# A change to a kernel

A Trainium2 kernel in raw Bass. Each change is traced through the code before it is run; then its result is given, and at the end why.

## The kernel

This version passes the check below. Parts that the changes do not touch are left out, as marked.

~~~python
import concourse.bass as bass
from concourse import mybir
from concourse.alu_op_type import AluOpType as ALU
from contextlib import ExitStack
import numpy as np
B, S, D = 16, 256, 256
H, HD = 16, 16
CTX = 77
E, TS, HID = 8, 128, 1024
SLOTS = E * TS
P = 128
NT = S // P
ND = D // P
G, R, Q, C = 4, 4, 4, 2
# ... lines 15 to 21 left out
BM, NMASK, EXPO, BQ, BK, BQ2, NCOLS = 0, 4, 5, 10, 14, 18, 22
ATTN_SCALE, XATTN_SCALE = 1.0 / 16.0, 1.0 / 4.0
PER = dict(
    x_in=16, ctx_in=16, mask_in=32, out=16,
# ... lines 26 to 36 stand in the diff
    d_ps=4, acc=4, rs_sum=1, rr=1, y=1,
)
WEIGHTS = ("wqk", "wv", "wq2", "w1", "w2")
PLAIN = ("wkv2", "wo", "wo2")
ORDER = dict(
    pe="""
# ... lines 43 to 48 left out
        m.combine.1 d.oproj2 c.shifted.2 m.dispatch.3 c.tr.0 m.outer.2.0 c.ob.0 c.scores.3 c.pv.2 m.slots.3 m.comb.2
        c.mt.3 m.outer.2.1 c.shifted.3 m.hidden.3.0 d.xt.3 m.combine.2 m.hidden.3.1 m.hidden.3.2 c.pv.3 m.hidden.3.3
# ... lines 51 to 61 stand in the diff
        m.cm.0 d.mask d.stats.2 m.edn.0 c.stats.1 d.kv c.xh.1 m.ds.0 d.xh.2 c.xt.1 m.row_max d.xt.2 l.cb.3 m.sl.0
        c.qd c.v c.kd d.mx2.0 m.hid.0.0 l.pr.3 m.hid.0.1 m.hid.0.2 d.sh2.0 m.cm.1 m.hid.0.3 l.acc.3 c.kl c.qs m.edn.1
        c.mx.0 m.ds.1 l.finish c.sh.0 m.sl.1 m.cb.0 d.mx2.1 m.hid.1.0 m.hid.1.1 m.pr.0 d.sh2.1 m.hid.1.2 m.cm.2
        m.hid.1.3 m.acc.0 m.keep m.edn.2 d.nrm2.0 m.ds.2 c.mx.1 m.cb.1 m.sl.2 c.sh.1 d.nrm2.1 m.pr.1 c.mx.2 m.hid.2.0
        m.hid.2.1 m.hid.2.2 m.cm.3 c.sh.2 m.acc.1 m.hid.2.3 m.edn.3 d.x2 d.stats.3 c.nrm.0 m.ds.3 c.mx.3 d.xh.3
# ... lines 67 to 87 stand in the diff
        m0.lt.1 m0.outer.0.0 m0.dispatch.1 m0.outer.0.1 c2.xt.1 m0.slots.1 m0.comb.0 c2.k c2.q m0.hidden.1.0
        m0.hidden.1.1 c2.v d1.xt.2 m0.hidden.1.2 m0.hidden.1.3 m0.combine.0 m0.lt.2 c2.scores.0 d1.q2 m0.outer.1.0
# ... lines 90 to 92 left out
        m0.outer.2.0 c2.scores.2 c2.pv.1 m0.slots.3 m0.comb.2 c2.mt.2 m0.outer.2.1 c2.shifted.2 c2.tr.0 m0.hidden.3.0
        d1.ob2.1 c2.scores.3 d1.oproj2 m0.hidden.3.1 c2.mt.3 m0.hidden.3.2 c2.pv.2 c2.shifted.3 m0.hidden.3.3 d1.xt.3
# ... lines 95 to 110 stand in the diff
        c0.stats.1 c0.xh.1 c0.xt.1 s0.lo.0 s0.columns s0.lo.1 c0.kd c0.qd c0.v c0.kl c0.qs c0.mx.0 c0.sh.0 c0.mx.1
        s0.gammas c0.sh.1 c0.mx.2 c0.sh.2 s0.se_lo.0.0 c0.nrm.0 c0.mx.3 c0.sh.3 s0.lo.2 s0.lo.3 d0.mask s0.se_lo.0.1
# ... lines 113 to 119 left out
        m0.acc.1 m0.hid.2.2 d1.nrm2.0 c2.mx.1 m0.edn.3 m0.hid.2.3 c2.sh.1 m0.ds.3 d1.nrm2.1 c2.mx.2 c2.sh.2 m0.cb.2
        m0.sl.3 c2.nrm.0 c2.mx.3 d1.x2 d1.stats.3 c2.sh.3 d1.xh.3 m0.hid.3.0 m0.hid.3.1 m0.pr.2 d1.xt.3 d1.xs
# ... lines 122 to 129 stand in the diff
FINISH = dict(
    pe="""
# ... lines 132 to 144 left out
        m-1.hidden.3.1 m-1.hidden.3.2 m-1.hidden.3.3 m-1.combine.2 m-1.outer.3.0 m-1.comb.3 m-1.outer.3.1
        m-1.combine.3
# ... lines 147 to 154 stand in the diff
        m-1.ge.0.2 m-1.ge.0.3 m-1.sl.1 m-1.ed.2 m-1.ec.0 m-1.ge.1.0 m-1.cb.0 m-1.pr.0 m-1.ge.1.1 m-1.ds.2 m-1.ge.1.2
# ... lines 156 to 158 left out
    dve="""
# ... lines 160 to 168 left out
        m-1.hid.2.0 m-1.hid.2.1 m-1.ds.3 m-1.cb.1 m-1.hid.2.2 m-1.pr.1 m-1.hid.2.3 m-1.sl.3 m-1.acc.1 m-1.hid.3.0
# ... lines 170 to 176 stand in the diff
    """,
)
MISC = """
    d.kv c.xt1 d.xt2 d.q2 d.mt2.0 c.mt.0 d.pv2.0 d.mt2.1 c.pv.0 d.tr2.0 d.pv2.1 d.ob2.0 c.mt.1 d.tr2.1 c.pv.1 d.ob2.1
    c.mt.2 d.oproj2 c.tr.0 c.ob.0 c.pv.2 c.mt.3 d.xt3 c.pv.3 c.tr.1 c.ob.1 c.oproj
""".split()
MISC_START = """
    c0.xt1 c0.mt.0 c0.pv.0 c0.mt.1 c0.pv.1 c0.mt.2 c0.tr.0 c0.ob.0 c0.pv.2 c0.mt.3 c0.pv.3 c0.tr.1 c0.ob.1 c0.oproj
    d0.kv d0.xt2 d0.q2 c1.xt1 d0.mt2.0 d0.pv2.0 d0.mt2.1 d0.tr2.0 d0.ob2.0 d0.pv2.1 d0.tr2.1 c1.mt.0 d0.ob2.1
    d0.oproj2 c1.pv.0 c1.mt.1 d0.xt3 c1.pv.1 c1.mt.2 c1.tr.0 c1.ob.0 c1.pv.2 c1.mt.3 d1.kv c1.pv.3 c1.tr.1 c1.ob.1
    c1.oproj c2.xt1 d1.xt2 d1.q2 c2.mt.0 d1.mt2.0 c2.pv.0 d1.pv2.0 d1.mt2.1 d1.tr2.0 d1.pv2.1 d1.ob2.0 c2.mt.1
    d1.tr2.1 c2.pv.1 c2.mt.2 c2.tr.0 d1.ob2.1 d1.oproj2 c2.mt.3 c2.pv.2 d1.xt3 c2.pv.3 c2.ob.0 c2.tr.1 c2.ob.1
    c2.oproj
""".split()
MISC_FINISH = """
    d-1.kv d-1.xt2 d-1.q2 d-1.mt2.0 d-1.pv2.0 d-1.mt2.1 d-1.tr2.0 d-1.ob2.0 d-1.pv2.1 d-1.tr2.1 d-1.ob2.1 d-1.oproj2
    d-1.xt3
""".split()
QUAD = """
    c.qkv d.oct.0 c.quad.0 d.oct.1 c.quad.1 c.quad.2 c.quad.3 d.logits
""".split()
QUAD_START = """
    c0.qkv c0.quad.0 c0.quad.1 c0.quad.2 c0.quad.3 d0.oct.0 d0.oct.1 c1.quad.0 c1.quad.1 d0.logits c1.quad.2
    c1.quad.3 c2.qkv c2.quad.0 d1.oct.0 d1.oct.1 c2.quad.1 c2.quad.2 c2.quad.3 d1.logits
""".split()
QUAD_FINISH = """
    d-1.oct.0 d-1.oct.1 d-1.logits
""".split()
RELEASE = {
    "d.xt2": ("xt2_lo", 1), "c.xt1": ("xt1_lo", 1), "d.xt3": ("xt3_lo", 1), "d.kv": ("v2_sb", 1), "d.q2": ("q2_sb", 1),
    "c.oproj": ("x1", 1), "d.oproj2": ("x2", 1), "c.qkv": ("v_sb", 1), "d.logits": ("lg_sb", 4),
}
for _k in range(2):
    RELEASE.update({f"d.mt2.{_k}": ("sh2", _k + 1), f"d.pv2.{_k}": ("xo2", _k + 1), f"d.tr2.{_k}": ("on2", _k + 1),
                    f"d.ob2.{_k}": ("od2", _k + 1), f"c.tr.{_k}": ("on", _k + 1), f"c.ob.{_k}": ("od", _k + 1),
                    f"d.oct.{_k}": ("ex2", _k + 1)})
for _k in range(4):
    RELEASE.update({f"c.mt.{_k}": ("sh", _k + 1), f"c.pv.{_k}": ("xo", _k + 1), f"c.quad.{_k}": ("ex", _k + 1)})
def users(ring, first, last):
    lead = dict(c=2, d=1)
    loop = [f"{name[0]}{b + lead[name[0]]}{name[1:]}" for b in range(1, B - 2) for name in ring]
    return first + loop + [f"{token[0]}{B - 1}{token[token.index('.'):]}" for token in last]
def user_before(ring, name, batch):
    order = MISC_USERS if ring is MISC else QUAD_USERS
    at = order.index(f"{name[0]}{batch}{name[1:]}")
    if at == 0:
        return None
    head, _, rest = order[at - 1].partition(".")
    return RELEASE[f"{head[0]}.{rest}"], int(head[1:])
MISC_USERS, QUAD_USERS = users(MISC, MISC_START, MISC_FINISH), users(QUAD, QUAD_START, QUAD_FINISH)
def run(steps, order, **batches):
    for entry in order.split():
        kind, name, *k = entry.split(".")
        steps[name](batches[kind], *(int(i) for i in k))
def run_list(steps, order):
    for entry in order.split():
        head, name, *k = entry.split(".")
        steps[name](int(head[1:]) % B, *(int(i) for i in k))
def program(engine, steps):
    run_list(steps, START[engine])
    for b in range(1, B - 2):
        run(steps, ORDER[engine], c=b + 2, d=b + 1, m=b, l=b - 1)
    run_list(steps, FINISH[engine])
def decoder_layer(nc, t_in, out):
    f32, f32r, i32 = mybir.dt.float32, mybir.dt.float32r, mybir.dt.int32
    ACT = mybir.ActivationFunctionType
    AX = mybir.AxisListType.X
    KB = 1024
    ctx = ExitStack()
    with ctx:
        base = [nc.sbuf_base + (-nc.sbuf_base) % 64]
        end = nc.sbuf_usable_end
        def region(nbytes):
            at = base[0]
            base[0] = at + nbytes + (-nbytes) % 32
            assert base[0] <= end, (base[0], end)
            return at
        def at(name, shape, dt, offset):
            return nc.alloc_sbuf_tensor_at(name, shape, dt, offset=offset)
        def sb(name, shape, dt=f32):
            return at(name, shape, dt, region(4 * int(np.prod(shape[1:]))))
# ... lines 258 to 295 left out
        q_d, qs = at("q_d", [P, Q, S], f32, r_qs), at("qs", [P, Q, S], f32r, r_qs)
        k_d, k_lo = at("k_d", [P, Q, S], f32, r_kl), at("k_lo", [P, Q, S], f32r, r_kl)
        k_hi = sb("k_hi", [P, Q, S], f32r)
        q_hi = at("q_hi", [P, Q, S], f32r, r_xa)
# ... lines 300 to 321 stand in the diff
        od2 = sb("od2", [P, C, S])
# ... lines 323 to 328 left out
        ones = sb("ones", [P, P], f32r)
        consts = sb("consts", [P, P + NCOLS])
        ident = consts[:, 0:P]
        cols = consts[:, P:P + NCOLS]
        biases = sb("biases", [P, 5 * D])
        bv, bo, bv2, bo2 = (biases[:, i * D:(i + 1) * D] for i in (0, 1, 3, 4))
# ... lines 335 to 341 stand in the diff
        st_d, mv_d = sb("st_d", [P, NT, 6]), sb("mv_d", [P, NT, 2])
# ... lines 343 to 367 left out
        ps = ctx.enter_context(nc.psum_tensor("ps", [P, 8, 512], f32))
# ... lines 369 to 374 left out
        def nth(name, b, k):
            return b * PER[name] + k
# ... lines 377 to 392 left out
        def _(pe):
# ... lines 394 to 403 left out
            def split(a, name):
                if not later(a):
                    pe.wait_ge(s["i_lo"], WEIGHTS.index(name) + 1)
# ... lines 407 to 431 left out
            def q_step(a):
# ... lines 433 to 439 left out
            def k_step(a):
# ... lines 441 to 450 left out
            def v_step(a):
# ... lines 452 to 456 left out
                last.then_inc(s["v_ps"], 1)
            def scores(a, n):
                quad_free(f"c.quad.{n}", a)
                if n == 0:
# ... lines 461 to 470 stand in the diff
                misc_free(f"c.mt.{n}", a)
                pe.wait_ge(s["md"], nth("md", a, n + 1))
# ... lines 473 to 475 left out
                last.then_inc(s["mt_ps"], 1)
# ... lines 477 to 491 stand in the diff
                misc_free(f"c.pv.{n}", a)
                pe.wait_ge(s["ex"], nth("ex", a, n + 1))
                if n == 0:
                    pe.wait_ge(s["v_sb"], nth("v_sb", a, 1))
# ... lines 496 to 500 left out
            def tr(a, c):
# ... lines 502 to 508 left out
            def ob(a, c):
# ... lines 510 to 515 left out
            def oproj(a):
# ... lines 517 to 524 left out
            def kv(a):
# ... lines 526 to 535 left out
            def q2_step(a):
# ... lines 537 to 544 left out
            def scores2(a, c):
                quad_free(f"d.oct.{c}", a)
                if c == 0:
                    pe.wait_ge(s["q2_sb"], nth("q2_sb", a, 1))
                    pe.wait_ge(s["km2"], nth("km2", a, 1))
                    pe.wait_ge(s["mk"], nth("mk", a, 3))
                for i in range(R):
# ... lines 552 to 583 stand in the diff
                pe.wait_ge(s["ex2"], nth("ex2", a, c + 1))
                if c == 0:
                    pe.wait_ge(s["v2_sb"], nth("v2_sb", a, 1))
# ... lines 587 to 591 left out
            def tr2(a, c):
# ... lines 593 to 599 left out
            def ob2(a, c):
# ... lines 601 to 606 left out
            def oproj2(a):
# ... lines 608 to 735 left out
            program("pe", dict(
                xt=xt, q=q_step, k=k_step, v=v_step, scores=scores, mt=mt, shifted=shifted, pv=pv, tr=tr, ob=ob, oproj=oproj,
                kv=kv, q2=q2_step, scores2=scores2, mt2=mt2, shifted2=shifted2, pv2=pv2, tr2=tr2, ob2=ob2, oproj2=oproj2,
                logits=logits, lt=lt, dispatch=dispatch, slots=slots, hidden=hidden, outer=outer, comb=comb,
                combine=combine, se_transp=se_transp, idle=idle))
        @block.scalar
        def _(act):
            def copy(o, i):
                return nc.scalar.activation(o, i, ACT.Copy)
            def halves(bank, rows=P):
                return ps[0:rows, bank, :].rearrange("p (k s) -> p k s", k=2)
# ... lines 747 to 751 left out
            def q_step(a):
# ... lines 753 to 757 left out
                for c in range(C):
                    last = nc.scalar.activation(q[:, c, :], ps[:, qkv_bank(a, 0), c * S:(c + 1) * S], ACT.Identity,
                                                scale=ATTN_SCALE, bias=bcol[:, 0, c:c + 1])
                last.then_inc(s["q_ev"], 1)
            def k_step(a):
                act.wait_ge(s["k_ps"], nth("k_ps", a, 1))
                if not later(a):
                    act.wait_ge(s["i_cols"], 1)
                for c in range(C):
                    last = nc.scalar.activation(k[:, c, :], ps[:, qkv_bank(a, 1), c * S:(c + 1) * S], ACT.Identity,
                                                bias=bcol[:, 1, c:c + 1])
                last.then_inc(s["k_ev"], 1)
# ... lines 770 to 782 stand in the diff
                    act.wait_ge(s["pv"], nth("pv", a, n))
                nc.scalar.activation(pt[:, :, :, :].rearrange("p i j s -> p i (j s)"), ps[:, 1:1 + R, :], ACT.Exp)\
                    .then_inc(s["ex"], 1)
            def xo_step(a, n):
                c, e = divmod(n, 2)
                act.wait_ge(s["pv"], nth("pv", a, n + 1))
                if c:
                    act.wait_ge(s["tr_ps"], nth("tr_ps", a, c))
                copy(xo[:, e, :], ps[:, 0, 0:S]).then_inc(s["xo"], 1)
            def od_step(a, c):
                act.wait_ge(s["ob_ps"], nth("ob_ps", a, c + 1))
                copy(od[:, c, :], ps[:, 0, 0:S]).then_inc(s["od"], 1)
            def q2_step(a):
                act.wait_ge(s["q2_ps"], nth("q2_ps", a, 1))
                for c in range(C):
# ... lines 798 to 806 stand in the diff
                    act.wait_ge(s["i_sps"], 2 * ND)
                if c:
                    act.wait_ge(s["pv2"], nth("pv2", a, c))
                nc.scalar.activation(pt2[:, :, :, :].rearrange("p i e s -> p i (e s)"), ps[0:CTX, 1:1 + R, :], ACT.Exp,
                                     bias=mkc[:, 0:1]).then_inc(s["ex2"], 1)
            def xo2_step(a, c):
                act.wait_ge(s["pv2"], nth("pv2", a, c + 1))
# ... lines 814 to 819 left out
            def logits(a, k):
# ... lines 821 to 825 left out
            def ed(b, c):
                act.wait_ge(s["cm"], nth("cm", b, c + 1))
                for e in range(2):
                    k = 2 * c + e
                    last = nc.scalar.activation(edt[:, e, :], ps[:, 6, e * S:(e + 1) * S], ACT.Exp,
                                                bias=cm[:, k:k + 1], accum_out=csum[:, k:k + 1])
                last.then_inc(s["ed"], 1)
            def ec(b, c):
# ... lines 834 to 862 left out
            def pr(b, c):
                act.wait_ge(s["pr_ps"], nth("pr_ps", b, c + 1))
                copy(pr_hi[:, :, :], halves(7)).then_inc(s["pr_hi"], 1)
            def cb(b, c):
# ... lines 867 to 874 left out
            def hi(_, n):
# ... lines 876 to 885 left out
            def se_squares(_):
# ... lines 887 to 890 left out
            def se_hi(_, dk, u):
                act.wait_ge(s["i_sps"], 2 * dk + u + 1)
                act.wait_ge(s["i_gxs"], 1)
# ... lines 894 to 900 stand in the diff
            V = nc.vector
            def minus(o, a, hi):
                return V.tensor_tensor(o, a, hi.bitcast(f32), ALU.subtract)
            def halves(bank, rows=P):
                return ps[0:rows, bank, :].rearrange("p (k s) -> p k s", k=2)
# ... lines 906 to 923 left out
            def xh_step(a, n):
# ... lines 925 to 929 left out
                scale = pw_n[:, 0, :]
                if n == 3:
# ... lines 932 to 941 left out
                    scale = sc3[:, 3, :]
# ... lines 943 to 954 left out
            def qd_step(a):
                dve.wait_ge(s["q_ev"], nth("q_ev", a, 1))
                if second_batch(a):
# ... lines 958 to 963 stand in the diff
            def kd_step(a):
                dve.wait_ge(s["k_ev"], nth("k_ev", a, 1))
                if second_batch(a):
# ... lines 967 to 974 stand in the diff
                    dve.wait_ge(s["i_vz"], 2)
                dve.wait_ge(s["v_ps"], nth("v_ps", a, 1))
                if second_batch(a):
                    dve.wait_ge(s["pv"], nth("pv", a - 1, Q))
                V.tensor_tensor(vz[:, :, :, 0:HD], ps[:, qkv_bank(a, 2), :].rearrange("p (t h d) -> p t h d", t=NT, h=H),
                                bv[:, :].rearrange("p (h d) -> p h d", h=H).unsqueeze(1).broadcast_to([P, NT, H, HD]),
                                ALU.add).then_inc(s["v_sb"], 1)
            def mx_step(a, n):
                dve.wait_ge(s["s_ps"], nth("s_ps", a, n + 1))
# ... lines 984 to 994 stand in the diff
                    dve.wait_ge(s["ob_ps"], nth("ob_ps", a, c))
                back = ps[:, 0, :].rearrange("p (e t i w) -> p e t i w", e=2, t=NT, i=R)
                V.reciprocal(rl[:, c, :, :, :], back[:, :, :, :, HD]).then_inc(s["rl"], 1)
                dve.wait_ge(s["rl"], nth("rl", a, c + 1))
# ... lines 999 to 1002 left out
            def x1_step(a):
                dve.wait_ge(s["o_ps"], nth("o_ps", a, 1))
                dve.wait_ge(s["x_bo"], nth("x_bo", a, 1))
                if later(a):
                    dve.wait_ge(s["x2"], nth("x2", a - 1, 1))
                V.tensor_tensor(x1[:, :, :], halves(0), x[:, :, :], ALU.add).then_inc(s["x1"], 1)
            def kv(a):
                dve.wait_ge(s["kv_ps"], nth("kv_ps", a, 1))
                if later(a):
# ... lines 1012 to 1018 stand in the diff
                                bv2[0:CTX, :].rearrange("p (h d) -> p h d", h=H), ALU.add).then_inc(s["v2_sb"], 1)
            def mask(a):
                dve.wait_ge(s["mask_in"], nth("mask_in", a, 32))
                if later(a):
                    dve.wait_ge(s["ex2"], nth("ex2", a - 1, C))
                V.tensor_scalar(mk_r[:, :, :], mk_i[:, :].unsqueeze(1).broadcast_to([P, 2 * NT, CTX]), 0.0, MASKED,
                                ALU.is_equal, ALU.mult).then_inc(s["mk"], 1)
                V.tensor_scalar(mkc[:, :], mkc_i[:, :], 0.0, -3.0e38, ALU.is_equal, ALU.mult).then_inc(s["mk"], 1)
                dve.wait_ge(s["mk"], nth("mk", a, 2))
# ... lines 1028 to 1042 stand in the diff
                    dve.wait_ge(s["ob2_ps"], nth("ob2_ps", a, c))
                back = ps[:, 0, :].rearrange("p (e t i w) -> p e t i w", e=2, t=NT, i=R)
                V.reciprocal(rl2[:, c, :, :, :], back[:, :, :, :, HD]).then_inc(s["rl2"], 1)
                dve.wait_ge(s["rl2"], nth("rl2", a, c + 1))
# ... lines 1047 to 1090 left out
            def hid(b, c, q):
# ... lines 1092 to 1094 left out
            def pr(b, c):
                dve.wait_ge(s["pr_hi"], nth("pr_hi", b, c + 1))
                minus(pr_lo[:, :, :], halves(7), pr_hi[:, :, :]).then_inc(s["pr_lo"], 1)
            def cb(b, c):
                dve.wait_ge(s["cb_hi"], nth("cb_hi", b, c + 1))
                hi, low = comb_tile(b)
# ... lines 1101 to 1120 left out
                last.then_inc(s["y"], 1)
# ... lines 1122 to 1129 stand in the diff
                    last = V.tensor_copy(bcol[own, :, :],
                                         braw[own, :].rearrange("p (b c u) -> p b c u", b=3, c=C)[:, :, :, u])
                last.then_inc(s["i_half"], 1)
                dve.wait_ge(s["i_half"], 2)
# ... lines 1134 to 1138 left out
            def lo(_, n):
# ... lines 1140 to 1166 left out
        def _(pool):
            Q_ = nc.gpsimd
            def power(o, i, col, w):
                return Q_.tensor_tensor(o, i, cols[:, col:col + 1].broadcast_to([P, w]), ALU.pow)
            def rstd(a, n):
# ... lines 1172 to 1174 left out
                Q_.tensor_tensor(pw_n[:, :, :].rearrange("p a b -> p (a b)")[:, 0:w],
                                 ve_n[:, :, :].rearrange("p a b -> p (a b)")[:, 0:w],
                                 cols[:, EXPO:EXPO + w], ALU.pow).then_inc(s[f"ln{n}_pw"], 1)
            def bias(a, n):
                o, row, signal = ((x, bo, "x_bo"), (x1, bo2, "x1_bo"))[n - 1]
                if not later(a):
                    pool.wait_ge(s["i_bias"], 16)
# ... lines 1182 to 1187 stand in the diff
                Q_.tensor_tensor(h_lo[:, part, :], h_f[:, part, :], h_hi[:, part, :].bitcast(f32), ALU.subtract)\
                    .then_inc(s["h_lo"], 1)
            Q_.memset(vz[:, :, :, :], 1.0).then_inc(s["i_vz"], 1)
            Q_.memset(v2z[:, :, :], 1.0).then_inc(s["i_vz"], 1)
            Q_.memset(ones_f[:, :], 1.0).then_inc(s["i_vz"], 1)
            Q_.memset(md[:, :, :, :], 0.0).then_inc(s["i_vz"], 1)
            Q_.memset(md2[:, :, :, :], 0.0).then_inc(s["i_vz"], 1)
            pool.wait_ge(s["i_const"], 16)
            def se_scale(_):
# ... lines 1197 to 1209 left out
            def lo(_, n):
                pool.wait_ge(s["i_hi"], n + 1)
                src, (hi, low) = once(WEIGHTS[n])
                for m in range(0, NM, 2):
# ... lines 1214 to 1220 stand in the diff
                return t[bass.ds(b, 1), :, :].rearrange("o (t p) d -> p (o t) d", p=P)
# ... lines 1222 to 1243 left out
            for u in range(2):
                for r in range(R):
                    at = HD * (R * u + r)
# ... lines 1247 to 1291 left out
    rows = _np.arange(P)
# ... lines 1293 to 1328 left out
~~~

## The check

Each version is built for the chip and then run in the instruction-level simulator with its race detector on. The run must end, and the outputs must be finite and agree with the reference within bounds. A version can fail by a data race, a semaphore race, a deadlock, NaN or inf, wrong values, a read of memory that it has not written, or a refusal by the build. The simulator fills memory that was never written with NaN and refuses most reads of bytes that still belong to an earlier tile.

## Change 1, to the kernel above

~~~diff
--- before.py
+++ after.py
@@ -26,11 +26,11 @@
     ln1_st=1, ln1_mv=1, ln1_ve=1, ln1_pw=1, ln1_xh=1, xt1_ps=1, xt1_hi=1, xt1_lo=1,
     ln2_st=1, ln2_mv=1, ln2_ve=1, ln2_pw=1, ln2_xh=1, xt2_ps=1, xt2_hi=1, xt2_lo=1,
     ln3_st=1, ln3_mv=1, ln3_ve=1, ln3_pw=1, ln3_sc=4, ln3_xh=1, xt3_ps=1, xt3_hi=1, xt3_lo=1,
-    x_bo=1, q_ps=1, q_ev=1, q_d=1, q_h=1, q_sb=1, k_ps=1, k_ev=1, k_d=1, k_h=1, k_lo=1, v_ps=1, v_sb=1,
-    s_ps=4, mx=4, md=4, mt_ps=4, mh=4, sh=4, st_ps=4, ex=4, pv=4, xo=4, tr_ps=2, rl=2, on=2, ob_ps=2, od=2,
+    x_bo=1, q_ps=1, q_ev=1, q_d=1, q_z=1, q_h=1, q_sb=1, k_ps=1, k_ev=1, k_d=1, k_h=1, k_m=1, k_lo=1, v_ps=1, v_sb=1,
+    s_ps=4, mx=4, md_hi=4, md=4, mt_ps=4, sh=4, st_ps=4, ex=4, pv=4, xo=4, tr_ps=2, rl=2, on=2, ob_ps=2, od=2,
     o_ps=1, x1=1, x1_bo=1,
-    kv_ps=1, km2=1, v2_sb=1, mk=3, q2_ps=1, q2_sb=1,
-    s2_ps=2, mx2=2, md2=2, mt2_ps=2, mh2=2, sh2=2, st2_ps=2, ex2=2, pv2=2, xo2=2, tr2_ps=2, rl2=2, on2=2, ob2_ps=2, od2=2,
+    kv_ps=1, km2=1, kms2=1, v2_sb=1, mk=3, q2_ps=1, q2_sb=1,
+    s2_ps=2, md2=2, mt2_ps=2, sh2=2, st2_ps=2, ex2=2, pv2=2, xo2=2, tr2_ps=2, rl2=2, on2=2, ob2_ps=2, od2=2,
     o2_ps=1, x2=1, xs_hi=1, xs_lo=1, lg_ps=4, lg_sb=4,
     res=1, rm=2, lt_ps=4, cm=4, ed=4, rc=4, edn=4, ds_ps=4, ds_hi=4, ds_lo=4, sl_ps=4, sl_hi=4, sl_lo=4,
     ec=4, cb_ps=4, cb_hi=4, cb_lo=4, h_ps=16, ge=16, h_hi=16, h_lo=16, pr_ps=4, pr_hi=4, pr_lo=4,
@@ -51,11 +51,11 @@
         d.logits.0 c.tr.1 d.logits.1 d.logits.2 c.ob.1 d.logits.3 c.oproj
     """,
     act="""
-        m.ed.0 m.ds.0 c.xt.1 m.sl.0 d.xt.2 l.pr.3 l.cb.3 c.k c.q d.q2 c.qh m.ge.0.0 c.kh m.ge.0.1 m.ge.0.2 d.mh2.0
-        m.ge.0.3 m.ed.1 d.ex2.0 m.ds.1 m.ec.0 c.mh.0 m.sl.1 m.cb.0 c.ex.0 m.ec.1 m.ge.1.0 d.xo2.0 m.ge.1.1 m.pr.0
-        m.ge.1.2 d.mh2.1 m.ge.1.3 m.ed.2 d.ex2.1 c.xo.0 m.ds.2 d.xo2.1 m.sl.2 d.od2.0 m.cb.1 c.mh.1 m.pr.1 c.ex.1
-        m.ge.2.0 m.ge.2.1 c.xo.1 d.od2.1 m.ge.2.2 m.ge.2.3 c.mh.2 m.ed.3 c.ex.2 m.ds.3 c.od.0 m.ec.2 c.xo.2 m.cb.2
-        m.sl.3 c.mh.3 m.pr.2 c.ex.3 d.xt.3 m.ge.3.0 m.ge.3.1 m.ge.3.2 c.xo.3 m.ge.3.3 m.ec.3 d.logits.0 d.logits.1
+        m.ed.0 m.ds.0 c.xt.1 m.sl.0 d.xt.2 l.pr.3 l.cb.3 c.k c.q d.q2 c.qh m.ge.0.0 c.kh m.ge.0.1 m.ge.0.2
+        m.ge.0.3 m.ed.1 d.ex2.0 m.ds.1 m.ec.0 m.sl.1 m.cb.0 c.ex.0 m.ec.1 m.ge.1.0 d.xo2.0 m.ge.1.1 m.pr.0
+        m.ge.1.2 m.ge.1.3 m.ed.2 d.ex2.1 c.xo.0 m.ds.2 d.xo2.1 m.sl.2 d.od2.0 m.cb.1 m.pr.1 c.ex.1
+        m.ge.2.0 m.ge.2.1 c.xo.1 d.od2.1 m.ge.2.2 m.ge.2.3 m.ed.3 c.ex.2 m.ds.3 c.od.0 m.ec.2 c.xo.2 m.cb.2
+        m.sl.3 m.pr.2 c.ex.3 d.xt.3 m.ge.3.0 m.ge.3.1 m.ge.3.2 c.xo.3 m.ge.3.3 m.ec.3 d.logits.0 d.logits.1
         d.logits.2 c.od.1 d.logits.3
     """,
     dve="""
@@ -67,21 +67,21 @@
         c.sh.3 m.cb.2 m.sl.3 m.pr.2 d.xt.3 m.acc.2 m.hid.3.0 m.hid.3.1 m.hid.3.2 c.nrm.1 d.xs m.hid.3.3 c.x1
     """,
     pool="""
-        c.rstd.1 d.rstd.2 c.bias.1 d.bias.2 m.hid.0.0 m.hid.0.1 m.hid.0.2 m.hid.0.3 m.hid.1.0 m.hid.1.1 m.hid.1.2
+        c.rstd.1 d.rstd.2 d.km c.bias.1 d.bias.2 m.hid.0.0 m.hid.0.1 m.hid.0.2 m.hid.0.3 m.hid.1.0 m.hid.1.1 m.hid.1.2
         m.hid.1.3 m.hid.2.0 m.hid.2.1 m.hid.2.2 m.hid.2.3 d.rstd.3 m.hid.3.0 m.hid.3.1 m.hid.3.2 m.hid.3.3
     """,
 )
 START = dict(
     pe="""
-        s0.idle.8 c0.xt.1 s0.idle.18 c0.k c0.q c0.v s0.idle.17 c0.scores.0 s0.idle.10 c0.mt.0 s0.idle.4 c0.shifted.0
-        s0.idle.7 c0.scores.1 c0.pv.0 s0.idle.6 c0.mt.1 s0.idle.4 c0.shifted.1 s0.idle.7 c0.scores.2 c0.pv.1
+        s0.idle.8 c0.xt.1 s0.idle.18 c0.k c0.q c0.v s0.idle.17 c0.scores.0 s0.idle.10 c0.mt.0 s0.idle.2 c0.shifted.0
+        s0.idle.7 c0.scores.1 c0.pv.0 s0.idle.6 c0.mt.1 s0.idle.2 c0.shifted.1 s0.idle.7 c0.scores.2 c0.pv.1
         s0.idle.6 c0.mt.2 s0.se_transp.0.0 s0.idle.2 c0.shifted.2 c0.tr.0 s0.idle.3 c0.ob.0 s0.idle.1 c0.scores.3
-        c0.pv.2 s0.se_transp.0.1 s0.idle.4 c0.mt.3 s0.idle.4 c0.shifted.3 s0.idle.8 c0.pv.3 s0.idle.2 c0.tr.1
+        c0.pv.2 s0.se_transp.0.1 s0.idle.4 c0.mt.3 s0.idle.2 c0.shifted.3 s0.idle.8 c0.pv.3 s0.idle.2 c0.tr.1
         s0.se_transp.1.0 s0.idle.2 c0.ob.1 s0.idle.2 c0.oproj s0.idle.3 d0.kv s0.se_transp.1.1 s0.idle.7 d0.xt.2
         s0.idle.5 d0.q2 s0.idle.3 c1.xt.1 d0.scores2.0 s0.idle.1 c1.k d0.mt2.0 c1.q d0.shifted2.0 c1.v s1.idle.2
-        d0.scores2.1 d0.pv2.0 s1.idle.3 d0.mt2.1 s1.idle.6 d0.shifted2.1 d0.tr2.0 s1.idle.3 d0.ob2.0 s1.idle.1
-        c1.scores.0 d0.pv2.1 s1.idle.3 d0.tr2.1 s1.idle.4 c1.mt.0 s1.idle.4 d0.ob2.1 c1.shifted.0 d0.oproj2 s1.idle.1
-        c1.scores.1 c1.pv.0 s1.idle.6 c1.mt.1 s1.idle.5 c1.shifted.1 s1.idle.4 d0.xt.3 s1.idle.6 d0.logits.0
+        d0.scores2.1 d0.pv2.0 s1.idle.3 d0.mt2.1 s1.idle.3 d0.shifted2.1 d0.tr2.0 s1.idle.3 d0.ob2.0 s1.idle.1
+        c1.scores.0 d0.pv2.1 s1.idle.3 d0.tr2.1 s1.idle.4 c1.mt.0 s1.idle.2 d0.ob2.1 c1.shifted.0 d0.oproj2 s1.idle.1
+        c1.scores.1 c1.pv.0 s1.idle.6 c1.mt.1 s1.idle.3 c1.shifted.1 s1.idle.4 d0.xt.3 s1.idle.6 d0.logits.0
         d0.logits.1 d0.logits.2 d0.logits.3 s1.idle.3 m0.lt.0 c1.scores.2 c1.pv.1 s1.idle.6 c1.mt.2 s1.idle.1
         m0.dispatch.0 c1.shifted.2 c1.tr.0 m0.slots.0 c1.ob.0 c1.scores.3 c1.pv.2 m0.hidden.0.0 c1.mt.3 m0.hidden.0.1
         c1.shifted.3 d1.kv m0.hidden.0.2 s1.idle.1 c1.pv.3 s1.idle.2 c1.tr.1 m0.hidden.0.3 c1.ob.1 s1.idle.2 c1.oproj
@@ -95,16 +95,16 @@
         m0.combine.2 c2.pv.3 d1.logits.0 c2.ob.0 d1.logits.1 c2.tr.1 d1.logits.2 c2.ob.1 d1.logits.3 c2.oproj
     """,
     act="""
-        c0.xt.1 s0.hi.0 s0.hi.1 c0.k c0.q c0.kh c0.qh s0.hi.2 c0.mh.0 c0.ex.0 s0.se_squares c0.xo.0 c0.mh.1 c0.ex.1
-        c0.xo.1 c0.mh.2 s0.se_hi.0.0 c0.ex.2 c0.od.0 s0.hi.3 c0.xo.2 s0.se_hi.0.1 c0.mh.3 c0.ex.3 c0.xo.3
-        s0.se_hi.1.0 c0.od.1 s0.se_hi.1.1 d0.xt.2 s0.hi.4 d0.q2 c1.xt.1 d0.mh2.0 c1.k c1.q d0.ex2.0 c1.kh c1.qh
-        d0.xo2.0 d0.mh2.1 d0.ex2.1 d0.od2.0 d0.xo2.1 c1.mh.0 d0.od2.1 c1.ex.0 c1.xo.0 c1.mh.1 c1.ex.1 d0.xt.3
-        d0.logits.0 d0.logits.1 d0.logits.2 d0.logits.3 m0.ed.0 c1.xo.1 c1.mh.2 m0.ds.0 c1.ex.2 m0.sl.0 c1.od.0
-        c1.xo.2 c1.mh.3 m0.ge.0.0 m0.ge.0.1 c1.ex.3 c1.xo.3 m0.ge.0.2 c1.od.1 m0.ge.0.3 m0.ec.0 m0.ed.1 m0.ds.1
+        c0.xt.1 s0.hi.0 s0.hi.1 c0.k c0.q c0.kh c0.qh s0.hi.2 c0.ex.0 s0.se_squares c0.xo.0 c0.ex.1
+        c0.xo.1 s0.se_hi.0.0 c0.ex.2 c0.od.0 s0.hi.3 c0.xo.2 s0.se_hi.0.1 c0.ex.3 c0.xo.3
+        s0.se_hi.1.0 c0.od.1 s0.se_hi.1.1 d0.xt.2 s0.hi.4 d0.q2 c1.xt.1 c1.k c1.q d0.ex2.0 c1.kh c1.qh
+        d0.xo2.0 d0.ex2.1 d0.od2.0 d0.xo2.1 d0.od2.1 c1.ex.0 c1.xo.0 c1.ex.1 d0.xt.3
+        d0.logits.0 d0.logits.1 d0.logits.2 d0.logits.3 m0.ed.0 c1.xo.1 m0.ds.0 c1.ex.2 m0.sl.0 c1.od.0
+        c1.xo.2 m0.ge.0.0 m0.ge.0.1 c1.ex.3 c1.xo.3 m0.ge.0.2 c1.od.1 m0.ge.0.3 m0.ec.0 m0.ed.1 m0.ds.1
         c2.xt.1 m0.sl.1 m0.pr.0 m0.cb.0 c2.k c2.q m0.ge.1.0 m0.ge.1.1 c2.kh c2.qh d1.xt.2 m0.ge.1.2 m0.ge.1.3 m0.ed.2
-        d1.q2 c2.mh.0 m0.ds.2 m0.ec.1 c2.ex.0 m0.sl.2 m0.cb.1 d1.mh2.0 d1.ex2.0 c2.xo.0 m0.ge.2.0 m0.pr.1 d1.xo2.0
-        m0.ge.2.1 m0.ge.2.2 d1.mh2.1 m0.ec.2 d1.ex2.1 m0.ed.3 m0.ge.2.3 d1.xo2.1 d1.od2.0 c2.mh.1 m0.ds.3 c2.ex.1
-        c2.xo.1 m0.cb.2 m0.sl.3 c2.mh.2 c2.ex.2 d1.od2.1 m0.ge.3.0 m0.pr.2 m0.ge.3.1 c2.mh.3 m0.ec.3 c2.xo.2 c2.ex.3
+        d1.q2 m0.ds.2 m0.ec.1 c2.ex.0 m0.sl.2 m0.cb.1 d1.ex2.0 c2.xo.0 m0.ge.2.0 m0.pr.1 d1.xo2.0
+        m0.ge.2.1 m0.ge.2.2 m0.ec.2 d1.ex2.1 m0.ed.3 m0.ge.2.3 d1.xo2.1 d1.od2.0 m0.ds.3 c2.ex.1
+        c2.xo.1 m0.cb.2 m0.sl.3 c2.ex.2 d1.od2.1 m0.ge.3.0 m0.pr.2 m0.ge.3.1 m0.ec.3 c2.xo.2 c2.ex.3
         d1.xt.3 m0.ge.3.2 c2.xo.3 c2.od.0 d1.logits.0 m0.ge.3.3 d1.logits.1 d1.logits.2 c2.od.1 d1.logits.3
     """,
     dve="""
@@ -122,8 +122,8 @@
         c2.nrm.1 m0.hid.3.2 m0.hid.3.3 m0.acc.2 c2.x1
     """,
     pool="""
-        c0.rstd.1 c0.bias.1 s0.se_scale d0.rstd.2 c1.rstd.1 d0.bias.2 s0.lo.4 d0.rstd.3 m0.hid.0.0 c1.bias.1
-        m0.hid.0.1 m0.hid.0.2 m0.hid.0.3 c2.rstd.1 c2.bias.1 d1.rstd.2 m0.hid.1.0 d1.bias.2 m0.hid.1.1 m0.hid.1.2
+        c0.rstd.1 c0.bias.1 s0.se_scale d0.rstd.2 d0.km c1.rstd.1 d0.bias.2 s0.lo.4 d0.rstd.3 m0.hid.0.0 c1.bias.1
+        m0.hid.0.1 d1.km m0.hid.0.2 m0.hid.0.3 c2.rstd.1 c2.bias.1 d1.rstd.2 m0.hid.1.0 d1.bias.2 m0.hid.1.1 m0.hid.1.2
         m0.hid.1.3 m0.hid.2.0 m0.hid.2.1 m0.hid.2.2 m0.hid.2.3 d1.rstd.3 m0.hid.3.0 m0.hid.3.1 m0.hid.3.2 m0.hid.3.3
     """,
 )
@@ -147,8 +147,8 @@
     """,
     act="""
         m-2.ed.0 m-2.ds.0 l-3.cb.3 m-2.sl.0 d-1.xt.2 m-2.ge.0.0 m-2.ge.0.1 l-3.pr.3 d-1.q2 m-2.ge.0.2 m-2.ge.0.3
-        m-2.ed.1 m-2.ds.1 m-2.ec.0 m-2.pr.0 d-1.mh2.0 m-2.sl.1 m-2.cb.0 d-1.ex2.0 m-2.ge.1.0 m-2.ge.1.1 m-2.ge.1.2
-        m-2.ge.1.3 m-2.ed.2 d-1.xo2.0 m-2.ds.2 m-2.ec.1 d-1.mh2.1 m-2.sl.2 m-2.cb.1 m-2.ec.2 d-1.ex2.1 d-1.od2.0
+        m-2.ed.1 m-2.ds.1 m-2.ec.0 m-2.pr.0 m-2.sl.1 m-2.cb.0 d-1.ex2.0 m-2.ge.1.0 m-2.ge.1.1 m-2.ge.1.2
+        m-2.ge.1.3 m-2.ed.2 d-1.xo2.0 m-2.ds.2 m-2.ec.1 m-2.sl.2 m-2.cb.1 m-2.ec.2 d-1.ex2.1 d-1.od2.0
         m-2.ge.2.0 m-2.pr.1 d-1.xo2.1 m-2.ge.2.1 m-2.ge.2.2 m-2.ge.2.3 d-1.od2.1 m-2.ed.3 m-2.ds.3 d-1.xt.3 m-2.pr.2
         m-2.cb.2 m-2.ec.3 m-2.sl.3 d-1.logits.0 d-1.logits.1 m-2.ge.3.0 d-1.logits.2 m-2.ge.3.1 m-2.ge.3.2
         d-1.logits.3 m-2.ge.3.3 m-1.ed.0 m-1.ds.0 m-1.sl.0 l-2.cb.3 l-2.pr.3 m-1.ed.1 m-1.ge.0.0 m-1.ge.0.1 m-1.ds.1
@@ -170,7 +170,7 @@
         m-1.cb.2 m-1.hid.3.1 m-1.pr.2 m-1.hid.3.2 m-1.hid.3.3 m-1.acc.2 m-1.cb.3 m-1.pr.3 m-1.acc.3 m-1.finish
     """,
     pool="""
-        d-1.rstd.2 d-1.bias.2 m-2.hid.0.0 m-2.hid.0.1 m-2.hid.0.2 m-2.hid.0.3 m-2.hid.1.0 m-2.hid.1.1 m-2.hid.1.2
+        d-1.rstd.2 d-1.km d-1.bias.2 m-2.hid.0.0 m-2.hid.0.1 m-2.hid.0.2 m-2.hid.0.3 m-2.hid.1.0 m-2.hid.1.1 m-2.hid.1.2
         m-2.hid.1.3 m-2.hid.2.0 m-2.hid.2.1 m-2.hid.2.2 m-2.hid.2.3 d-1.rstd.3 m-2.hid.3.0 m-2.hid.3.1 m-2.hid.3.2
         m-2.hid.3.3 m-1.hid.0.0 m-1.hid.0.1 m-1.hid.0.2 m-1.hid.0.3 m-1.hid.1.0 m-1.hid.1.1 m-1.hid.1.2 m-1.hid.1.3
         m-1.hid.2.0 m-1.hid.2.1 m-1.hid.2.2 m-1.hid.2.3 m-1.hid.3.0 m-1.hid.3.1 m-1.hid.3.2 m-1.hid.3.3
@@ -300,22 +300,20 @@
         vz = sb("vz", [P, NT, H, VW])
         pt = sb("pt", [P, R, NT, S])
         mx = sb("mx", [P, Q, R, NT])
-        md = sb("md", [P, NT, R, 32])
-        mh = sb("mh", [P, S], f32r)
-        sh = sb("sh", [P, S], f32r)
+        r_md = region(KB)
+        md, md_hi = at("md", [P, NT, R, 32], f32, r_md), at("md_hi", [P, NT, R, 32], f32r, r_md)
+        qz = sb("qz", [P, Q, S], f32r)
         xo = sb("xo", [P, 2, S])
         rl = sb("rl", [P, C, 2, NT, R])
         on = sb("on", [P, NT, R, 2, HD])
         od = sb("od", [P, C, S])
         q2 = sb("q2", [P, C, S])
-        km2 = sb("km2", [P, 2, C, CTX])
+        km2, kms2 = sb("km2", [P, C, 2, CTX]), sb("kms2", [P, C, 2, CTX])
         v2z = sb("v2z", [CTX, H, VW])
         r_pt2 = region(8 * KB)
         pt2 = at("pt2", [CTX, R, 2, S], f32, r_pt2)
-        mx2 = sb("mx2", [P, C, R, 2 * NT])
-        md2 = sb("md2", [P, 2 * NT, R, 32])
-        mh2 = sb("mh2", [P, 2, S], f32r)
-        sh2 = sb("sh2", [P, 2, S], f32r)
+        md2 = sb("md2", [P, NT, 2, R, 32])
+        sh2 = sb("sh2", [P, 2, S])
         xo2 = sb("xo2", [P, 2, S])
         rl2 = sb("rl2", [P, C, 2, NT, R])
         on2 = sb("on2", [P, NT, R, 2, HD])
@@ -335,7 +333,7 @@
         braw = sb("braw", [P, 3 * G])
         bcol = sb("bcol", [P, 3, C])
         bk2c = sb("bk2c", [P, C])
-        half = sb("half", [P, 2])
+        half = sb("half", [P, 7])
         bk2m = sb("bk2m", [P, 2, C])
         st, mv = sb("st", [P, NT, 6]), sb("mv", [P, NT, 2])
         ve, pw = sb("ve", [P, 2, NT]), sb("pw", [P, 2, NT])
@@ -461,10 +459,10 @@
                     pe.wait_ge(s["q_sb"], nth("q_sb", a, 1))
                     pe.wait_ge(s["k_lo"], nth("k_lo", a, 1))
                 for t in range(NT):
-                    for keys, first in ((k_hi, True), (k_lo, False)):
+                    for queries, keys, first in ((qs, k_hi, True), (qz, k_lo, False)):
                         for i in range(R):
                             rows = slice(32 * i, 32 * i + 32)
-                            last = te.matmul(ps[:, 1 + i, t * S:(t + 1) * S], qs[rows, n, t * P:(t + 1) * P],
+                            last = te.matmul(ps[:, 1 + i, t * S:(t + 1) * S], queries[rows, n, t * P:(t + 1) * P],
                                              keys[rows, n, :], start=first, stop=not first)
                 last.then_inc(s["s_ps"], 1)
             def mt(a, n):
@@ -477,15 +475,11 @@
             def shifted(a, n):
                 pe.wait_ge(s["sh"], nth("sh", a, n + 1))
                 for j in range(NT):
-                    for keys, first in ((k_hi, True), (k_lo, False)):
+                    for queries, keys, first in ((qs, k_hi, True), (qz, k_lo, False)):
                         for i in range(R):
                             rows = slice(32 * i, 32 * i + 32)
-                            te.matmul(ps[:, 1 + i, j * S:(j + 1) * S], keys[rows, n, j * P:(j + 1) * P], qs[rows, n, :],
-                                      start=first, stop=False)
-                    for i in range(R):
-                        rows = slice(32 * i, 32 * i + 32)
-                        last = te.matmul(ps[:, 1 + i, j * S:(j + 1) * S], ones[rows, :], sh[rows, :],
-                                         start=False, stop=True)
+                            last = te.matmul(ps[:, 1 + i, j * S:(j + 1) * S], keys[rows, n, j * P:(j + 1) * P],
+                                             queries[rows, n, :], start=first, stop=not first)
                 last.then_inc(s["st_ps"], 1)
             def pv(a, n):
                 c, e = divmod(n, 2)
@@ -552,32 +546,29 @@
                     one = slice(32 * i, 32 * i + 1)
                     te.matmul(ps[:, 1 + i, 0:4 * CTX], ones[one, :], mk_r[one, :, :].rearrange("p u c -> p (u c)"),
                               start=True, stop=False)
-                for e in range(2):
-                    for t in range(NT):
-                        at = (2 * e + t) * CTX
-                        for i in range(R):
-                            rows = slice(32 * i, 32 * i + 32)
-                            last = te.matmul(ps[:, 1 + i, at:at + CTX], q2[rows, c, t * P:(t + 1) * P],
-                                             km2[rows, e, c, :], start=False, stop=(e, t) == (1, NT - 1))
+                for t in range(NT):
+                    for i in range(R):
+                        rows = slice(32 * i, 32 * i + 32)
+                        last = te.matmul(ps[:, 1 + i, 2 * t * CTX:2 * (t + 1) * CTX], q2[rows, c, t * P:(t + 1) * P],
+                                         km2[rows, c, :, :].rearrange("p e k -> p (e k)"), start=False, stop=t == NT - 1)
                 last.then_inc(s["s2_ps"], 1)
             def mt2(a, c):
                 misc_free(f"d.mt2.{c}", a)
                 pe.wait_ge(s["md2"], nth("md2", a, c + 1))
-                for u in range(2 * NT):
-                    last = te.transpose(ps[:, 0, u * P:(u + 1) * P], md2[:, u, :, :].rearrange("p i w -> p (i w)"),
-                                        ident[:, :])
+                for e in range(2):
+                    for t in range(NT):
+                        last = te.transpose(ps[:, 0, e * S + t * P:e * S + (t + 1) * P],
+                                            md2[:, t, e, :, :].rearrange("p i w -> p (i w)"), ident[:, :])
                 last.then_inc(s["mt2_ps"], 1)
             def shifted2(a, c):
                 pe.wait_ge(s["sh2"], nth("sh2", a, c + 1))
+                if c == 0:
+                    pe.wait_ge(s["kms2"], nth("kms2", a, 1))
                 for e in range(2):
                     for i in range(R):
                         rows = slice(32 * i, 32 * i + 32)
-                        te.matmul(ps[0:CTX, 1 + i, e * S:(e + 1) * S], km2[rows, e, c, :], q2[rows, c, :],
-                                  start=True, stop=False)
-                    for i in range(R):
-                        rows = slice(32 * i, 32 * i + 32)
-                        last = te.matmul(ps[0:CTX, 1 + i, e * S:(e + 1) * S], ones[rows, 0:CTX], sh2[rows, e, :],
-                                         start=False, stop=True)
+                        last = te.matmul(ps[0:CTX, 1 + i, e * S:(e + 1) * S], kms2[rows, c, e, :], sh2[rows, e, :],
+                                         start=True, stop=True)
                 last.then_inc(s["st2_ps"], 1)
             def pv2(a, c):
                 misc_free(f"d.pv2.{c}", a)
@@ -770,13 +761,14 @@
             def qh_step(a):
                 act.wait_ge(s["q_d"], nth("q_d", a, 1))
                 act.wait_ge(s["v_ps"], nth("v_ps", a, 1))
+                nc.scalar.activation(qz[:, :, :], q_d[:, :, :], ACT.Identity, scale=half[:, 0:1]).then_inc(s["q_z"], 1)
                 copy(q_hi[:, :, :], q_d[:, :, :]).then_inc(s["q_h"], 1)
             def kh_step(a):
                 act.wait_ge(s["k_d"], nth("k_d", a, 1))
                 copy(k_hi[:, :, :], k_d[:, :, :]).then_inc(s["k_h"], 1)
-            def mh_step(a, n):
-                act.wait_ge(s["mt_ps"], nth("mt_ps", a, n + 1))
-                copy(mh[:, :], ps[:, 0, 0:S]).then_inc(s["mh"], 1)
+                act.wait_ge(s["k_h"], nth("k_h", a, 1))
+                nc.scalar.activation(k_d[:, :, :], k_d[:, :, :], ACT.Identity, scale=half[:, 0:1], bias=half[:, 3:4])\
+                    .then_inc(s["k_m"], 1)
             def ex(a, n):
                 act.wait_ge(s["st_ps"], nth("st_ps", a, n + 1))
                 if n:
@@ -798,9 +790,6 @@
                     last = nc.scalar.activation(q2[:, c, :], ps[:, 0, c * S:(c + 1) * S], ACT.Identity,
                                                 scale=XATTN_SCALE, bias=bcol[:, 2, c:c + 1])
                 last.then_inc(s["q2_sb"], 1)
-            def mh2_step(a, c):
-                act.wait_ge(s["mt2_ps"], nth("mt2_ps", a, c + 1))
-                copy(mh2[:, :, :], halves(0)).then_inc(s["mh2"], 1)
             def ex2(a, c):
                 act.wait_ge(s["st2_ps"], nth("st2_ps", a, c + 1))
                 if not c and not later(a):
@@ -894,7 +883,7 @@
                 nc.scalar.activation(W["se"][0][:, dk, u * 512:(u + 1) * 512], ps[:, 5, :], ACT.Identity,
                                      scale=gxs[:, dk:dk + 1]).then_inc(s["i_shi"], 1)
             program("act", dict(
-                xt=xt, q=q_step, k=k_step, qh=qh_step, kh=kh_step, mh=mh_step, ex=ex, xo=xo_step, od=od_step, q2=q2_step, mh2=mh2_step, ex2=ex2, xo2=xo2_step,
+                xt=xt, q=q_step, k=k_step, qh=qh_step, kh=kh_step, ex=ex, xo=xo_step, od=od_step, q2=q2_step, ex2=ex2, xo2=xo2_step,
                 od2=od2_step, logits=logits, ed=ed, ec=ec, ds=ds, sl=sl, ge=ge, pr=pr, cb=cb, hi=hi, se_squares=se_squares, se_hi=se_hi))
         @block.vector
         def _(dve):
@@ -958,6 +947,7 @@
                     dve.wait_ge(s["st_ps"], nth("st_ps", a - 1, Q))
                 twice(q_d, q).then_inc(s["q_d"], 1)
             def qs_step(a):
+                dve.wait_ge(s["q_z"], nth("q_z", a, 1))
                 dve.wait_ge(s["q_h"], nth("q_h", a, 1))
                 V.scalar_tensor_tensor(qs[:, :, :], q_hi[:, :, :].bitcast(f32), cols[:, NMASK:NMASK + 1], q_d[:, :, :],
                                        ALU.mult, ALU.add).then_inc(s["q_sb"], 1)
@@ -967,8 +957,9 @@
                     dve.wait_ge(s["st_ps"], nth("st_ps", a - 1, Q))
                 twice(k_d, k).then_inc(s["k_d"], 1)
             def kl_step(a):
-                dve.wait_ge(s["k_h"], nth("k_h", a, 1))
-                minus(k_lo[:, :, :], k_d[:, :, :], k_hi[:, :, :]).then_inc(s["k_lo"], 1)
+                dve.wait_ge(s["k_m"], nth("k_m", a, 1))
+                V.scalar_tensor_tensor(k_lo[:, :, :], k_hi[:, :, :].bitcast(f32), half[:, 2:3], k_d[:, :, :],
+                                       ALU.mult, ALU.add).then_inc(s["k_lo"], 1)
             def v_step(a):
                 if not later(a):
                     dve.wait_ge(s["i_bias"], 16)
@@ -984,11 +975,13 @@
                 V.tensor_reduce(mx[:, n, :, :], ps[:, 1:1 + R, :].rearrange("p i (t s) -> p i t s", t=NT), AX, ALU.max,
                                 negate=True).then_inc(s["mx"], 1)
                 dve.wait_ge(s["mx"], nth("mx", a, n + 1))
-                V.tensor_copy(md[:, :, :, 0:32:HD], mx[:, n, :, :].rearrange("p i t -> p t i").unsqueeze(3).broadcast_to([P, NT, R, 2])).then_inc(s["md"], 1)
+                top = mx[:, n, :, :].rearrange("p i t -> p t i")
+                V.tensor_copy(md_hi[:, :, :, HD], top).then_inc(s["md_hi"], 1)
+                dve.wait_ge(s["md_hi"], nth("md_hi", a, n + 1))
+                V.tensor_tensor(md[:, :, :, HD + 1], top, md[:, :, :, HD], ALU.subtract).then_inc(s["md"], 1)
             def sh_step(a, n):
-                dve.wait_ge(s["mh"], nth("mh", a, n + 1))
-                V.scalar_tensor_tensor(sh[:, :], mh[:, :].bitcast(f32), cols[:, NMASK:NMASK + 1], ps[:, 0, 0:S],
-                                       ALU.mult, ALU.add).then_inc(s["sh"], 1)
+                dve.wait_ge(s["mt_ps"], nth("mt_ps", a, n + 1))
+                V.tensor_tensor(qz[:, n, :], ps[:, 0, 0:S], qz[:, n, :].bitcast(f32), ALU.add).then_inc(s["sh"], 1)
             def nrm(a, c):
                 dve.wait_ge(s["tr_ps"], nth("tr_ps", a, c + 1))
                 if c:
@@ -1012,7 +1005,7 @@
                     dve.wait_ge(s["pv2"], nth("pv2", a - 1, C))
                 for c in range(C):
                     for e in range(2):
-                        last = V.tensor_scalar(km2[:, e, c, :], ps[:, 0, D + c * CTX:D + (c + 1) * CTX],
+                        last = V.tensor_scalar(km2[:, c, e, :], ps[:, 0, D + c * CTX:D + (c + 1) * CTX],
                                                half[:, e:e + 1], bk2m[:, e, c:c + 1], ALU.mult, ALU.add)
                 last.then_inc(s["km2"], 1)
                 V.tensor_tensor(v2z[:, :, 0:HD], ps[0:CTX, 0, 0:D].rearrange("p (h d) -> p h d", h=H),
@@ -1028,15 +1021,17 @@
                 V.tensor_scalar(mkc[:, :], mkc[:, :], 4.0, None, ALU.mult).then_inc(s["mk"], 1)
             def mx2_step(a, c):
                 dve.wait_ge(s["s2_ps"], nth("s2_ps", a, c + 1))
-                V.tensor_reduce(mx2[:, c, :, :], ps[:, 1:1 + R, 0:4 * CTX].rearrange("p i (u c) -> p i u c", u=2 * NT), AX,
-                                ALU.max, negate=True).then_inc(s["mx2"], 1)
-                dve.wait_ge(s["mx2"], nth("mx2", a, c + 1))
-                V.tensor_copy(md2[:, :, :, 0:32:HD], mx2[:, c, :, :].rearrange("p i u -> p u i").unsqueeze(3)
-                              .broadcast_to([P, 2 * NT, R, 2])).then_inc(s["md2"], 1)
+                every = ps[:, 1:1 + R, 0:4 * CTX].rearrange("p i (t e k) -> p i t e k", t=NT, e=2)
+                for e in range(2):
+                    last = V.tensor_reduce(md2[:, :, e, :, HD * (1 - e)].rearrange("p t i -> p i t"), every[:, :, :, e, :],
+                                           AX, ALU.max, negate=True)
+                last.then_inc(s["md2"], 1)
             def sh2_step(a, c):
-                dve.wait_ge(s["mh2"], nth("mh2", a, c + 1))
-                V.scalar_tensor_tensor(sh2[:, :, :], mh2[:, :, :].bitcast(f32), cols[:, NMASK:NMASK + 1], halves(0),
-                                       ALU.mult, ALU.add).then_inc(s["sh2"], 1)
+                dve.wait_ge(s["mt2_ps"], nth("mt2_ps", a, c + 1))
+                for e in range(2):
+                    last = V.scalar_tensor_tensor(sh2[:, e, :], q2[:, c, :], half[:, e:e + 1],
+                                                  ps[:, 0, e * S:(e + 1) * S], ALU.mult, ALU.add)
+                last.then_inc(s["sh2"], 1)
             def nrm2(a, c):
                 dve.wait_ge(s["tr2_ps"], nth("tr2_ps", a, c + 1))
                 if c:
@@ -1122,8 +1117,14 @@
             def columns(_):
                 dve.wait_ge(s["i_const"], 16)
                 V.tensor_scalar(half[:, 0:1], cols[:, NMASK:NMASK + 1], 1.0, None, ALU.add)
-                V.tensor_scalar(half[:, 1:2], cols[:, NMASK:NMASK + 1], -1.0, None, ALU.mult).then_inc(s["i_half"], 1)
+                V.tensor_scalar(half[:, 1:2], cols[:, NMASK:NMASK + 1], -1.0, None, ALU.mult)
+                V.tensor_scalar(half[:, 2:3], cols[:, NMASK:NMASK + 1], -1.0, -1.0, ALU.mult, ALU.add)
+                own_row = ident[:, :].rearrange("p (i w) -> p w i", i=R)
+                for at, w in ((4, HD), (5, 0), (6, HD + 1)):
+                    last = V.tensor_reduce(half[:, at:at + 1], own_row[:, w:w + 1, :], AX, ALU.add)
+                last.then_inc(s["i_half"], 1)
                 dve.wait_ge(s["i_half"], 1)
+                V.tensor_tensor(half[:, 3:4], half[:, 4:5], half[:, 6:7], ALU.add)
                 dve.wait_ge(s["i_bcol"], 10 * 16)
                 for u in range(2):
                     own = slice(64 * u, 64 * u + 64)
@@ -1182,6 +1183,11 @@
                 pool.wait_ge(s[f"ln{n}_xh"], nth(f"ln{n}_xh", a, 1))
                 Q_.tensor_tensor(o[:, :, :], o[:, :, :], row[:, :].unsqueeze(1).broadcast_to([P, NT, D]), ALU.add)\
                     .then_inc(s[signal], 1)
+            def km(a):
+                pool.wait_ge(s["km2"], nth("km2", a, 1))
+                for e in range(2):
+                    last = Q_.tensor_scalar(kms2[:, :, e, :], km2[:, :, e, :], half[:, 4 + e:5 + e], None, ALU.add)
+                last.then_inc(s["kms2"], 1)
             def hid(b, c, q):
                 pool.wait_ge(s["h_hi"], nth("h_hi", b, 4 * c + q + 1))
                 part = slice(2 * q, 2 * q + 2)
@@ -1214,7 +1220,7 @@
                     part = slice(m, m + 2)
                     last = Q_.tensor_tensor(low[:, part, :], src[:, part, :], hi[:, part, :].bitcast(f32), ALU.subtract)
                 last.then_inc(s["i_w2lo"], 1)
-            program("pool", dict(rstd=rstd, bias=bias, hid=hid, se_scale=se_scale, lo=lo))
+            program("pool", dict(rstd=rstd, bias=bias, km=km, hid=hid, se_scale=se_scale, lo=lo))
         @block.sync
         def _(sp):
             def tokens(t, b):
~~~

### Trace

1. Hunks in order.
- `PER`: adds `q_z, k_m, md_hi, kms2`; drops `mh, mh2, mx2`.
- `ORDER/START/FINISH`: `mh`/`mh2` leave ACT; `d.km` joins Pool; idle counts shrink.
- Buffers: `md`/`md_hi` alias `r_md` (1 KiB); new `qz`, `kms2`; `km2` becomes `[P,C,2,CTX]`; `md2` is `[P,NT,2,R,32]`; `sh2` becomes f32; `half` has 7 columns.
- PE `scores`, `shifted`: the second pass uses `qz`; the `ones × sh` matmul goes. Banks 1–4.
- PE `scores2`, `mt2`, `shifted2`: new layouts; `shifted2` reads `kms2`, `sh2`.
- ACT `qh_step` writes `qz`; `kh_step` rewrites `k_d` with `half[:,0]`, `half[:,3]`.
- DVE `qs_step`, `kl_step`, `mx_step`, `sh_step`, `kv`, `mx2_step`, `sh2_step`, `columns` change.
- Pool gains `km`.

2. Space. Added: `qz` 4096 B, `kms2` 1232 B. Removed: `mh`, `sh` 2048 B, `mh2` 2048 B, `mx2` 128 B. Net growth is about 1.1 KiB; the other allocations are left out, so no total can be formed. `md` needs 2·4·32·4 = 1024 B, exactly `region(KB)`.

3. Constants. The old `sh = mh*NMASK + ps` and `half0 = NMASK+1`, `half1 = -NMASK` fit NMASK = 0 on rows 0–15 of each 32 and −1 on rows 16–31. Then `half0` = 1/0, `half1` = 0/1, `half2` = −1/0. The reduce over `i` of `ident` gives `half4` = 1 on row 16, `half5` = 1 on row 0, `half6` = 1 on row 17. `half3 = half4+half6` follows `dve.wait_ge(s["i_half"], 1)`, so its inputs are complete. `i_half` still gets one increment in this block.

4. Self-attention values. `k_d` becomes k on rows 0–15, 1 on rows 16–17, 0 elsewhere; `k_lo = k_hi*half2 + k_d` is k−k_hi above, with ones on 16–17. `qz` is q above, 0 below, so the scores are unchanged up to rounding. `md` column 16 holds −max rounded, column 17 the rest; after the transpose these are rows 16–17, added into `qz[:, n]`. `shifted` then yields score − max. Each `n` has its own slice, and `qh_step` resets all four per batch. The arithmetic agrees.

5. Cross-attention values. Head `e=0` sits on rows 0–15: −max at column `HD*(1-0)`=16, `kms2` row 16 = 0 + `half4` = 1. Head `e=1`: column 0, `half5`. `scores2` writes columns 0–153 and 154–307, layout `(t e k)`, which `every` reads. Only the mask matmul has `start=True` per bank, as the PSUM rule needs. `mt2` columns `e*S+t*P` match `sh2_step`. Consistent.

6. Does ACT read `half` after it is written? `qh_step` waits on `q_d`; DVE START runs `s0.columns` before `c0.kd c0.qd`. `half[:,0]` completes before `i_half` reaches 1, which DVE waits for. The write of `half[:,3]` carries no increment itself, but later come `last.then_inc(s["i_half"], 1)` and `dve.wait_ge(s["i_half"], 2)`, then `twice(k_d, k).then_inc(k_d)`, which `kh_step` waits for. The Trainium skill, "PSUM — Partial Sum Buffer", states that the VectorE queue is strict FIFO and that engine-attached increments fire on completion. The chain holds.

7. `k_d`/`k_lo` alias `r_kl`. ACT reads `k_d` (`k_h`), waits `k_h`, rewrites it (`k_m`); DVE waits `k_m` ≥ a+1 before writing `k_lo`. That wait also covers `k_hi`. Closed by `act.wait_ge(s["k_h"], …)`.

8. `qz` across batches. ACT's rewrite for batch a must follow PE's `shifted(a-1,3)`. `qd_step` waits `st_ps` at `nth(a-1,Q)` under `second_batch(a)`, whose body is left out. Independently, ACT ran `ex(a-1,3)`, which waits `st_ps` = 4a, before `qh(a)`: `c0.ex.3` precedes `c1.qh`, `c1.ex.3` precedes `c2.qh`, and likewise in ORDER. `qs_step` waits `q_z` before overwriting `q_d` under the name `qs`; `scores` waits `q_sb`. `sh_step(n)` waits `mt_ps`, downstream of `md`, `mx`, `s_ps(n)`, so `scores(n)` has finished reading. Ordered.

9. `md`, `md2` reuse. `mx_step(n+1)` waits `s_ps(n+2)`, a PE increment issued after `mt(n)`; DVE also waited `mt_ps` in `sh(n)`, which precedes `mx(n+1)` (`c0.sh.0 c0.mx.1`). `md2` likewise (`d.sh2.0 … d.mx2.1`). The read of `md[...,HD]` follows the `md_hi` wait. Columns other than 16–17 come from the Pool memset under the name `md`; the transpose lines of `mt` are left out.

10. Waits removed with `mh`, `mh2`. `mt_ps` and `mt2_ps` are now waited on by DVE. RELEASE uses `sh`, `sh2`, each still 4 and 2 per batch, on the instruction that reads bank 0. After `mt` and `mt2`, bank 0 now has one reader.

11. `q2` gains a DVE reader. Read after write: `mt2_ps` ← `md2` ← `s2_ps` ← `q2_sb`. Overwrite by ACT `q2(a+1)`: ACT earlier ran `ex2(a,1)`, waiting `st2_ps` = 2a+2, which follows `sh2` = 2a+2. `sh2` overwrite: `mt2(c=1)` is issued after `shifted2(0)`, and `s2_ps` matmuls between them complete in order. Safe.

12. Pool `km`: can `kms2` or `km2` be overwritten early? `km(a)` waits `km2` = a+1; DVE `kv(a)` waited `pv2` = 2a, after `shifted2(a-1,1)` read `kms2`. DVE `kv(a+1)` waits `pv2` = 2a+2, after `shifted2(a,0)` waited `kms2` = a+1, so Pool's reads are done. `half4/5` precede `kv(0)` on DVE. `km` is called once each for d0, d1, d2…d14, d15, so counts are 1…16. The two Pool instructions write disjoint slices, and each core handles its own partitions in order.

13. Deadlock through `km`. START: `d0.km` needs `d0.kv` on DVE, needing PE `d0.kv`, issued before `d0.xt.2`; `c1.rstd.1` behind it feeds `c1.xt.1`, later on PE. `d1.km` sits between `m0.hid.0.0` and `m0.hid.0.1`'s successor `m0.hid.0.2`; PE `d1.kv` comes after `m0.hidden.0.1` and before `m0.hidden.0.2`, so it depends on nothing behind `d1.km`. The DVE position of `d1.kv` is left out. ORDER: PE `d.kv` is first in MISC, and DVE `d.kv` precedes `m.hid.0.0`; DVE steps before it need only `c.rstd.1`-independent work (`c.xh.1` follows). No cycle appears in the printed lines.

14. Operand legality. `shifted2` pairs f32 `kms2` and f32 `sh2`, the types of `km2` and `q2`. `sh_step` and `sh2_step` take one PSUM input each. Pool touches SBUF only. ACT pointers are `[P,1]` f32. `qz` is written as f32r and read by PE as f32r. On a strided f32r write into `md_hi` read back as `md`, the Trainium skill does not say.

15. Weighing. No step reached a failure. The residual risks, in order: a builder check on the `md_hi`/`md` alias or f32r writes, the space limit, and a cycle through unseen DVE order. The riskiest new access is ACT's rewrite of `qz`, closed by `act.wait_ge(s["st_ps"], …)` in `ex` and by `dve.wait_ge(s["q_z"], …)`. The version is expected to pass.

Verdict before the run: it passes the check (chance of passing: 72 in 100).

### Result

The version read memory that it had not written, or went out of bounds.

~~~text
RuntimeError: Attempt to read data for sbuf tensor md_102 (id: 59) accessed memory that's potentially conflicting with
  - md_hi_103 (line 255, 
~~~

## Trying a fix

The message, cut after `(line 255, `, refuses a read of `md` (`md_102`, id 59) because bytes it covers still belong to `md_hi_103`. The change put both names at `r_md`. In `mx_step`, `tensor_copy` writes column `HD` as `md_hi`, and the next `tensor_tensor` reads that column as `md`; the memset under `md` no longer owns those bytes. `mt` waits on `md` and, likely, transposes the whole `md` tile, column `HD` included. With the cure tried here, every byte of `md` is written under that name, while the rounding to f32r is kept. A small separate `md_hi` supplies this: round into it, copy it into `md`, and subtract it from `top`. The aliases `q_d`/`qs` and `k_d`/`k_lo` are never read under the name that lost the bytes.

~~~diff
--- before.py
+++ after.py
@@ -301,6 +301,6 @@
         pt = sb("pt", [P, R, NT, S])
         mx = sb("mx", [P, Q, R, NT])
-        r_md = region(KB)
-        md, md_hi = at("md", [P, NT, R, 32], f32, r_md), at("md_hi", [P, NT, R, 32], f32r, r_md)
+        md = sb("md", [P, NT, R, 32])
+        md_hi = sb("md_hi", [P, NT, R], f32r)
         qz = sb("qz", [P, Q, S], f32r)
         xo = sb("xo", [P, 2, S])
@@ -977,7 +977,8 @@
                 dve.wait_ge(s["mx"], nth("mx", a, n + 1))
                 top = mx[:, n, :, :].rearrange("p i t -> p t i")
-                V.tensor_copy(md_hi[:, :, :, HD], top).then_inc(s["md_hi"], 1)
+                V.tensor_copy(md_hi[:, :, :], top).then_inc(s["md_hi"], 1)
                 dve.wait_ge(s["md_hi"], nth("md_hi", a, n + 1))
-                V.tensor_tensor(md[:, :, :, HD + 1], top, md[:, :, :, HD], ALU.subtract).then_inc(s["md"], 1)
+                V.tensor_copy(md[:, :, :, HD], md_hi[:, :, :].bitcast(f32))
+                minus(md[:, :, :, HD + 1], top, md_hi[:, :, :]).then_inc(s["md"], 1)
             def sh_step(a, n):
                 dve.wait_ge(s["mt_ps"], nth("mt_ps", a, n + 1))
~~~

`md` now has one name for all its bytes, and both readers of `md_hi` follow its semaphore. The semaphore counts stay the same. The unmarked copy precedes the marked subtract on the same queue, as in `kv`, and `sh_step`'s wait on `mt_ps` protects reuse of both tiles. The separate tile costs 32 bytes per partition, a small space risk. A fault in the later cross-attention steps, which the stopped run may not have reached, weighs more. Chance of passing: 82 in 100.

The patched version passed the check.

The run confirms that the check accepts a separate `md_hi` copied into `md`; that `mt` reads column `HD` was a guess at left-out lines. It does not show the result on a chip, where the patched version was not run. The shared name conflict is removed; the printed waits already ordered the write before the read, so the patch meets the check's rule and mends no fault that the printed lines show for a chip. The price is 32 bytes per partition, one more `tensor_copy` in each `mx_step`, and the change's rounding in place.

## Why change 1 failed

The rule comes from the check's description: most reads are refused when their bytes still belong to an earlier tile, and waits do not alter that. Before the change `md` had its own allocation and was written, in the printed lines, only under its own name. Only the checker objects: both names address the same bytes, and `dve.wait_ge(s["md_hi"], …)` orders the write before the read (not run on a chip).

The trace in hindsight. Step 9 reached the line and closed it on order alone: "The read of `md[...,HD]` follows the `md_hi` wait." It took an ordered read for an accepted one and did not ask under which name column 16 was last written, though the diff prints that.

Step 14 returned to the alias and left it open, although the check's description states the refusal. Step 15 listed it only as a possible "builder check"; the refusal belongs to the simulator. Step 15 also called ACT's rewrite of `qz` the riskiest new access, and the patched version passes with that rewrite untouched.

To carry over. When a change places two SBUF tensors at one offset, check for each read that the last write of those bytes used the same tensor name; a semaphore wait does not satisfy this simulator check. A separate small tile, copied into the tensor that is read, passed here where a second tensor over the same bytes was refused.
